# A change to a kernel

A Trainium2 kernel in raw Bass. Each change is traced through the code before it is run; then its result is given, and at the end why.

## The inputs

From the reference program:

~~~python
kernel_name = 'mk_hybrid_d2_jaxref_r8_1127d9'
~~~

The reference program's inputs, by name, type and shape:

~~~text
L0_attn_a_resid_pre: float32 [8, 256, 256]
L0_attn_a_Wq: float32 [2048, 256]
L0_attn_a_Wk: float32 [2048, 256]
L0_attn_a_Wv: float32 [2048, 256]
L0_attn_a_Wo: float32 [256, 2048]
L0_attn_b_attn_norm_w: float32 [256]
L0_attn_b_Wq: float32 [256, 256]
L0_attn_b_Wk: float32 [256, 256]
L0_attn_b_Wv: float32 [256, 256]
L0_attn_b_Wg: float32 [256, 256]
L0_attn_b_Wo: float32 [256, 256]
L0_attn_b_conv_wq: float32 [256, 4]
L0_attn_b_conv_wk: float32 [256, 4]
L0_attn_b_conv_wv: float32 [256, 4]
L0_attn_b_gnorm_w: float32 [32]
L0_attn_b_mlp_norm_w: float32 [256]
L0_attn_b_W_gate: float32 [256, 704]
L0_attn_b_W_down: float32 [352, 256]
L0_ffn_router_w: float32 [16, 256]
L0_ffn_w_gate: float32 [16, 256, 176]
L0_ffn_w_up: float32 [16, 256, 176]
L0_ffn_w_down: float32 [16, 176, 256]
L0_ffn_sh_gate: float32 [256, 704]
L0_ffn_sh_up: float32 [256, 704]
L0_ffn_sh_down: float32 [704, 256]
L0_ffn_sh_gate_w: float32 [256, 1]
L1_attn_a_Wq: float32 [2048, 256]
L1_attn_a_Wk: float32 [2048, 256]
L1_attn_a_Wv: float32 [2048, 256]
L1_attn_a_Wg: float32 [2048, 256]
L1_attn_a_Wo: float32 [256, 2048]
L1_attn_a_Ws1: float32 [16, 256]
L1_attn_a_Ws2: float32 [1024, 16]
L1_attn_a_bs2: float32 [1024]
L1_attn_a_g_norm_weight: float32 [128]
L1_attn_b_norm_w: float32 [256]
L1_attn_b_select_proj_w: float32 [256, 256]
L1_attn_b_select_proj_b: float32 [256]
L1_attn_b_select_gate: float32 [256]
L1_attn_b_x_proj_w: float32 [384, 256]
L1_attn_b_dt_proj_w: float32 [256, 128]
L1_attn_b_dt_proj_b: float32 [256]
L1_attn_b_A_log: float32 [256, 128]
L1_attn_b_D_param: float32 [256]
L1_attn_b_out_proj_w: float32 [256, 256]
L1_ffn_gate_w: float32 [8, 256]
L1_ffn_w1: float32 [8, 176, 256]
L1_ffn_w2: float32 [8, 256, 176]
L1_ffn_w3: float32 [8, 176, 256]
L1_ffn_sw1: float32 [352, 256]
L1_ffn_sw2: float32 [256, 352]
L1_ffn_sw3: float32 [352, 256]
~~~

## The kernel

This version passes the check below. Parts that the changes do not touch are left out, as marked.

~~~python
from contextlib import ExitStack
import numpy as np
import concourse.bass as bass
from concourse import mybir
F32 = mybir.dt.float32
BF16 = mybir.dt.bfloat16
F32R = mybir.dt.float32r
ALU = mybir.AluOpType
ACT = mybir.ActivationFunctionType
AX = mybir.AxisListType.X
P = 128
B, S, D = 8, 256, 256
KC = D // P
TILES = B * S // P
CHUNKS = 4
CT = TILES // CHUNKS
N = CT * P
SEQS = N // S
LN_EPS = 1e-5
CAUSAL = S + P
class Chain:
    def __init__(self, eng, sem, base, per):
        self.eng, self.sem, self.base, self.per, self.k = eng, sem, base, per, 0
    def mark(self, ins):
        ins.then_inc(self.sem, 1)
        self.k += 1
    def wait(self, carrier=None):
# ... lines 28 to 30 left out
    def link(self, ins, carrier=None):
# ... lines 32 to 38 left out
        sb = lambda name, shape, dt=F32: ctx.enter_context(nc.sbuf_tensor(name, shape, dt))
# ... lines 40 to 50 left out
        self.xT = sb("xT", [P, KC, N])
# ... lines 52 to 63 left out
def dve_stats(nc, sh, dve, c, new, chain, var_ready, rstd_ready, kept=None):
    for j in range(CT):
        chain.mark(nc.vector.bn_stats(sh.bn[:, j, :], new[:, j, :]))
    chain.wait(carrier=sh.scratch[:, :])
    for j in range(CT):
        chain.mark(nc.vector.bn_aggr(sh.moments[:, j, :], sh.bn[:, j, :]))
    chain.wait(carrier=sh.scratch[:, :])
# ... lines 71 to 82 left out
        last = nc.vector.tensor_scalar(sh.xn[:, j, :], sh.x[:, bass.ds(c * CT + j, 1), :],
                                       sh.mean[:, bass.ds(c * CT + j, 1)],
                                       sh.rstd[:, bass.ds(c * CT + j, 1)],
                                       ALU.subtract, ALU.mult)
    last.then_inc(xn_ready, 1)
def dve_first_normalised(nc, sh, dve, xn_ready, kept=None, written=None):
# ... lines 89 to 93 left out
def pe_three(nc, bank, highs, lows, start, stop, **kw):
    nc.tensor.matmul(bank, highs[0], highs[1], start=start, stop=False, **kw)
    nc.tensor.matmul(bank, highs[0], lows[1], start=False, stop=False, **kw)
    return nc.tensor.matmul(bank, lows[0], highs[1], start=False, stop=stop, **kw)
def pool_low(nc, value, high, low):
    return nc.gpsimd.tensor_tensor(low, value, high.bitcast(F32), ALU.subtract)
def pe_features(nc, src, ident, banks, done):
    for kc in range(KC):
# ... lines 102 to 104 left out
        last.then_inc(done, 1)
def dve_add_residual(nc, sh, dve, c, out, out_used, kept):
    dve.wait_ge(kept, c)
    nc.vector.tensor_tensor(sh.fresh[:, :, :], sh.x[:, tiles(c), :], out[:, :, :], ALU.add).then_inc(out_used, 1)
    dve.wait_ge(out_used, c + 1)
def pool_carry(nc, sh, i):
    nc.gpsimd.tensor_tensor(sh.pool_scratch[:, i:i + 1], sh.minus_half[:, 0:1], sh.minus_half[:, 0:1], ALU.add)
def stream_late(sp, units, used, load, late_used, late_load):
    def again(c, t, i, target, first=False):
        if target is not None:
            sp.wait_ge(used, c * units + t + 1)
            load(target, i)
        if not first:
            sp.wait_ge(late_used, c * units + t - 1)
        late_load(t, i)
    def chunk(c, first=False, last=False):
        for i in range(2):
            again(c, i, i, i + 2, first)
        with sp.Fori(1, units // 2 - 1) as pair:
            for i in range(2):
                again(c, 2 * pair + i, i, 2 * pair + i + 2)
        for i in range(2):
            again(c, units - 2 + i, i, None if last else i)
    for i in range(2):
        load(i, i)
    chunk(0, first=True)
    with sp.Fori(1, CHUNKS - 1) as c:
        chunk(c)
    chunk(CHUNKS - 1, last=True)
def load_block(nc, sh):
# ... lines 135 to 139 left out
    with nc.Block() as block:
        @block.sync
        def _(sp):
            for c in range(CHUNKS):
                sp.dma_start(sh.x[:, c * CT:(c + 1) * CT, :], xs[:, c * CT:(c + 1) * CT, :]).then_inc(x_in, 16)
                sp.wait_ge(x_in, 16 * (c + 1))
# ... lines 146 to 169 left out
def store_block(nc, sh):
    out_done = sh.sem("out_done")
    with nc.Block() as block:
        @block.sync
        def _(sp):
            sp.dma_start(sh.dram["out"].rearrange("b (h p) d -> p (b h) d", p=P), sh.x[:, 0:TILES, :]).then_inc(out_done, 16)
            sp.wait_ge(out_done, 16)
def l0_attention_block(nc, sh):
    d = sh.dram
    H, DH = 16, 128
    SCALE = float(DH) ** -0.5
    CLIP = 1024.0
    QCOLS = [(0, P), (P, CAUSAL)]
    s = lambda name: sh.sem(f"a0_{name}")
    bias_in = s("bias_in")
# ... lines 185 to 190 stand in the diff
    inv_ready, probs_ready, turned = s("inv_ready"), s("probs_ready"), s("turned")
    probsT_ready = [s(f"probsT_ready{i}") for i in range(SEQS)]
    z_done, z_ready, wo_done = s("z_done"), s("z_ready"), s("wo_done")
    out_used, kept, own, var_ready, rstd_ready = s("out_used"), s("kept"), s("own"), s("var"), s("rstd")
    with ExitStack() as ctx:
        sb = lambda name, shape, dt=F32: ctx.enter_context(nc.sbuf_tensor(f"a0_{name}", shape, dt))
# ... lines 197 to 202 stand in the diff
        clipped = sb("clipped", [P, SEQS, CAUSAL])
        biased = sb("biased", [P, SEQS, CAUSAL])
        top, neg_top = sb("top", [P, SEQS, 2]), sb("neg_top", [P, SEQS, 2])
        sums, inv = sb("sums", [P, SEQS, 2]), sb("inv", [P, SEQS, 2])
        exps = sb("exps", [P, SEQS, CAUSAL])
        probs = sb("probs", [P, SEQS, CAUSAL])
        probsT = sb("probsT", [P, SEQS, CAUSAL])
        z = sb("z", [P, 2, N])
        qb, kb, vb, zb = (ps(f"{n}_bank", [P, N]) for n in "qkvz")
        score = ps("score", [P, SEQS, N])
        out = ps("out", [P, CT, D])
        block = ctx.enter_context(nc.Block())
        @block.sync
        def _(sp):
            def load_w(h, i):
                sp.dma_start(w[:, i, :, :, :].rearrange("p a k m -> p (a k m)"),
                             d["a0_w"][bass.ds(h, 1), :, 0:3 * D].rearrange("a p m -> (a p) m")).then_inc(w_in[i], 16)
            def load_wo(h, i):
                sp.dma_start(wo[:, i, :],
                             d["a0_w"][bass.ds(h, 1), :, 3 * D:4 * D].rearrange("a p m -> (a p) m")).then_inc(wo_in[i], 16)
            stream_late(sp, H, v_done, load_w, wo_done, load_wo)
        @block.tensor
# ... lines 225 to 238 stand in the diff
                for j in range(CT):
                    for kc in range(KC):
                        last = nc.tensor.matmul(vb[:, j * DH:(j + 1) * DH], sh.xT[:, kc, j * P:(j + 1) * P],
                                                w[:, i, 2, kc, :], start=kc == 0, stop=kc == KC - 1)
                last.then_inc(v_done, 1)
            def scores(c, k2, i):
                n = c * H + 2 * k2 + i
                pe.wait_ge(q_ready, n + 1)
                pe.wait_ge(k_ready, n + 1)
                for b in range(SEQS):
                    pe.wait_ge(probsT_ready[b], n)
                    for half in range(2):
                        t0, (c0, c1) = b * S, QCOLS[half]
                        last = nc.tensor.matmul(score[:, b, c0:c1], q[:, t0 + half * P:t0 + (half + 1) * P],
                                                k[:, t0:t0 + (half + 1) * P], start=True, stop=True)
                    last.then_inc(scores_done, 1)
            def turn(c, k2, i):
                n = c * H + 2 * k2 + i
                for b in range(SEQS):
                    pe.wait_ge(probs_ready, 2 * n + b + 1)
                    for blk in range(3):
                        last = nc.tensor.transpose(score[:, b, blk * P:(blk + 1) * P],
                                                   probs[:, b, blk * P:(blk + 1) * P], sh.ident[:, :])
                    last.then_inc(turned, 1)
            def values(c, k2, i):
                n = c * H + 2 * k2 + i
                pe.wait_ge(v_ready, n + 1)
                pe.wait_ge(z_ready, n)
                for b in range(SEQS):
                    pe.wait_ge(probsT_ready[b], n + 1)
                    nc.tensor.matmul(zb[:, b * S:(b + 1) * S], v[:, i, 2 * b, :], probsT[:, b, 0:S],
                                     start=True, stop=False, skip_group_check=True)
# ... lines 271 to 323 stand in the diff
                output(c, H // 2 - 1, 1, last_head=True)
        @block.scalar
        def _(act):
            act.dma_start(bias[:, :, :], d["a0_bias"]).then_inc(bias_in, 16)
            def take_q(c, k2, i):
                n = c * H + 2 * k2 + i
                act.wait_ge(q_done, n + 1)
                act.wait_ge(scores_done, 2 * n)
                nc.scalar.activation(q[:, :], qb[:, :], ACT.Copy, scale=SCALE).then_inc(q_ready, 1)
            def take_k(c, k2, i):
                act.wait_ge(k_done, c * H + 2 * k2 + i + 1)
                nc.scalar.activation(k[:, :], kb[:, :], ACT.Copy).then_inc(k_ready, 1)
            def take_v(c, k2, i):
                n = c * H + 2 * k2 + i
                act.wait_ge(v_done, n + 1)
                nc.scalar.activation(v[:, i, :, :].rearrange("p j e -> p (j e)"), vb[:, :], ACT.Copy).then_inc(v_ready, 1)
            def softmax(c, k2, i, b):
                n = c * H + 2 * k2 + i
                act.wait_ge(top_ready, 2 * n + b + 1)
                act.wait_ge(probs_ready, 2 * n)
                for half in range(2):
                    c0, c1 = QCOLS[half]
                    last = nc.scalar.activation(exps[:, b, c0:c1], biased[:, b, c0:c1], ACT.Exp,
                                                bias=neg_top[:, b, half:half + 1],
                                                accum_out=sums[:, b, half:half + 1])
                last.then_inc(exps_done, 1)
# ... lines 350 to 391 stand in the diff
            LINKS = H * PER_HEAD + STATS_LINKS
            dve.wait_ge(bias_in, 16)
            with dve.Fori(0, CHUNKS) as c:
                with dve.Fori(0, H // 2) as k2:
                    for i in range(2):
                        h = 2 * k2 + i
                        n = c * H + h
                        chain = Chain(dve, own, c * LINKS + h * PER_HEAD, PER_HEAD)
                        for b in range(SEQS):
# ... lines 401 to 406 left out
                            for half in range(2):
                                c0, c1 = QCOLS[half]
                                chain.mark(nc.vector.tensor_reduce(top[:, b, half:half + 1], biased[:, b, c0:c1],
# ... lines 410 to 413 left out
                        for b in range(SEQS):
                            dve.wait_ge(exps_done, 2 * n + b + 1)
                            nc.vector.reciprocal(inv[:, b, :], sums[:, b, :]).then_inc(inv_ready, 1)
                        chain.done()
                        dve.wait_ge(turned, 2 * n + 1)
                        nc.vector.tensor_copy(probsT[:, 0, :], score[:, 0, 0:CAUSAL]).then_inc(probsT_ready[0], 1)
                        dve.wait_ge(z_done, n + 1)
                        nc.vector.tensor_copy(z[:, i, :], zb[:, :]).then_inc(z_ready, 1)
                chain = Chain(dve, own, c * LINKS + H * PER_HEAD, STATS_LINKS)
                dve_normalise(nc, sh, c + 1, xn_ready)
                dve.wait_ge(wo_done, (c + 1) * H)
# ... lines 425 to 428 left out
def ffn_block(nc, sh, tag, weights, router, sel, experts, top, n_tiles, gated):
    R = experts + 1
    T = n_tiles
# ... lines 432 to 438 left out
    xn_ready, xT_banked, xT_ready = s("xn_ready"), s("xT_banked"), s("xT_ready")
# ... lines 440 to 443 left out
    down_done, out_used = s("down_done"), s("out_used")
    own, init, var_ready, rstd_ready = s("own"), s("init"), s("var"), s("rstd")
    kept = s("kept")
    gu_high, gu_low, down_high, down_low = s("gu_high"), s("gu_low"), s("down_high"), s("down_low")
    hidden_high, hidden_low, x_low = s("hidden_high"), s("hidden_low"), s("x_low")
    with ExitStack() as ctx:
        sb = lambda name, shape, dt=F32: ctx.enter_context(nc.sbuf_tensor(f"{tag}_{name}", shape, dt))
# ... lines 451 to 455 left out
        x_h, x_l = sb("x_h", [P, KC, N], F32R), sb("x_l", [P, KC, N], F32R)
# ... lines 457 to 461 left out
        exps = sb("exps", [P, CT, R])
        total = sb("total", [P, CT])
        inv = sb("inv", [P, CT])
        probs = sb("probs", [P, CT, experts + pad])
# ... lines 466 to 478 left out
        turned = bcast[1][:, 0:N // 2].bitcast(BF16)
        block = ctx.enter_context(nc.Block())
        @block.sync
        def _(sp):
            sp.dma_start(rt[:, :, :], router).then_inc(rt_in, 16)
            def load_gate_up(t, i):
                sp.dma_start(gu[:, i, :], weights[bass.ds(t, 1), :, 0:2 * KC * P]
                             .rearrange("a p m -> (a p) m")).then_inc(w_gu_in[i], 16)
            def load_down(t, i):
                sp.dma_start(down[:, i, :],
                             weights[bass.ds(t, 1), :, 2 * KC * P:2 * KC * P + D]
                             .rearrange("a p m -> (a p) m")).then_inc(w_down_in[i], 16)
            stream_late(sp, T, gu_low, load_gate_up, down_low, load_down)
        @block.tensor
        def _(pe):
            def gate_up(c, k, i, first):
                n = c * T + 2 * k + i
                pe.wait_ge(gu_low, n + 1)
                if not first:
                    pe.wait_ge(silu_done, n - 1)
                for a_, bank, done in ((0, gate[i], gate_done), (1, up[i], up_done)):
                    if a_ and not first:
                        pe.wait_ge(act_done, n - 1)
                    for kc in range(KC):
                        cols = slice((a_ * KC + kc) * P, (a_ * KC + kc + 1) * P)
                        last = pe_three(nc, bank[:, :], (gu_h[:, i, cols], x_h[:, kc, :]), (gu_l[:, i, cols], x_l[:, kc, :]),
                                     kc == 0, kc == KC - 1)
                    last.then_inc(done, 1)
            def broadcast(c, k, i, first):
                t = 2 * k + i
                if not first:
                    pe.wait_ge(hidden_done, c * T + t - 1)
                nc.tensor.matmul(bcast[i][:, :], onehot[:, bass.ds(t * P, P)], shares[:, :],
                                 start=True, stop=True).then_inc(bcast_done, 1)
            def project(c, k, i, first=False, last_tile=False):
                n = c * T + 2 * k + i
                pe.wait_ge(down_low, n + 1)
                pe.wait_ge(hidden_low, n + 1)
                if first:
                    pe.wait_ge(out_used, c)
# ... lines 519 to 524 left out
            with pe.Fori(0, CHUNKS) as c:
                pe.wait_ge(xn_ready, c)
                pe.wait_ge(silu_done, c * T)
                pe_features(nc, sh.xn, sh.ident, gate, xT_banked)
                pe.wait_ge(xT_ready, 2 * (c + 1))
                pe.wait_ge(hidden_done, c * T)
# ... lines 531 to 536 left out
                pe.wait_ge(x_low, c + 1)
# ... lines 538 to 559 left out
        def _(act):
            act.dma_start(onehot[:, :], sel).then_inc(hot_in, 16)
            def high_gate_up(c, k, i, first=False):
                act.wait_ge(w_gu_in[i], 16 * (c * PAIRS + k + 1))
                if first:
                    act.wait_ge(up_done, c * T)
                else:
                    act.wait_ge(up_done, c * T + 2 * k + i - 1)
                nc.scalar.activation(gu_h[:, i, :], gu[:, i, :], ACT.Copy).then_inc(gu_high, 1)
            def high_down(c, k, i, first=False):
                act.wait_ge(w_down_in[i], 16 * (c * PAIRS + k + 1))
                if first:
                    act.wait_ge(down_done, c * T)
                else:
                    act.wait_ge(down_done, c * T + 2 * k + i - 1)
                nc.scalar.activation(down_h[:, i, :], down[:, i, :], ACT.Copy).then_inc(down_high, 1)
            def silu(c, k, i, first=False):
                n = c * T + 2 * k + i
                act.wait_ge(gate_done, n + 1)
                if first:
                    act.wait_ge(hidden_done, c * T)
# ... lines 581 to 583 left out
            def high_hidden(c, k, i):
                act.wait_ge(hidden_done, c * T + 2 * k + i + 1)
                nc.scalar.activation(hidden_h[:, i, :], hidden[:, i, :], ACT.Copy).then_inc(hidden_high, 1)
            def step(c, k, i, following=None):
                silu(c, k, i)
                if following:
                    high_gate_up(c, *following)
                high_down(c, k, i)
                high_hidden(c, k, i)
            with act.Fori(0, CHUNKS) as c:
                high_gate_up(c, 0, 0, first=True)
                high_gate_up(c, 0, 1, first=True)
                for kc in range(KC):
                    act.wait_ge(xT_banked, 2 * c + kc + 1)
                    nc.scalar.activation(sh.xT[:, kc, :], gate[kc][:, :], ACT.Copy)
                    nc.scalar.activation(x_h[:, kc, :], gate[kc][:, :], ACT.Copy).then_inc(xT_ready, 1)
                act.wait_ge(shifted, c + 1)
                nc.scalar.activation(exps[:, :, :], logit[:, :, :], ACT.Exp).then_inc(exps_done, 1)
# ... lines 602 to 615 left out
        def _(pool):
            nc.gpsimd.memset(parts[:, :, :], 0.0).then_inc(init, 1)
            nc.gpsimd.memset(probs[:, :, :], -1.0).then_inc(init, 1)
# ... lines 619 to 621 left out
            def low(value, high, out_, high_done, n, done):
                pool.wait_ge(high_done, n)
                pool_low(nc, value, high, out_).then_inc(done, 1)
# ... lines 625 to 628 left out
            def chunk(c, last=False):
                n = c * T
                low_gate_up(n + 2, 0)
                low_gate_up(n + 3, 1)
                low_down(n, 0)
                low_down(n + 1, 1)
                with pool.Fori(1, PAIRS - 1) as pair:
                    for i in range(2):
                        low_gate_up(n + 2 * pair + i + 2, i)
                        low_down(n + 2 * pair + i, i)
                low_down(n + T - 2, 0)
                low_down(n + T - 1, 1)
                if not last:
                    for i in range(2):
                        low_gate_up(n + T + i, i)
                pool_rstd(nc, sh, pool, c, var_ready, rstd_ready)
# ... lines 645 to 650 left out
        def _(dve):
# ... lines 652 to 670 left out
            with dve.Fori(0, CHUNKS) as c:
                chain = Chain(dve, own, c * LINKS, LINKS)
                link = chain.link
                dve.wait_ge(xT_ready, 2 * c + 2)
                nc.vector.tensor_tensor(x_l[:, :, :], sh.xT[:, :, :], x_h[:, :, :].bitcast(F32), ALU.subtract).then_inc(x_low, 1)
# ... lines 676 to 707 left out
                nc.vector.tensor_copy(shares[:, :], turned).then_inc(shares_ready, 1)
# ... lines 709 to 714 left out
                dve.wait_ge(down_done, (c + 1) * T)
# ... lines 716 to 719 left out
def retention_block(nc, sh):
    d = sh.dram
    H, DK, TAPS, EPS, MT = 8, 32, 4, 1e-5, 3
    HT = H // KC
    s = lambda name: sh.sem(f"rt_{name}")
    w_in = [s(f"w_in{i}") for i in range(9)]
    init, xn_ready = s("init"), s("xn_ready")
    sq_done, ms_ready, r_ready, normed = s("sq_done"), s("ms_ready"), s("r_ready"), s("normed")
    xT_banked, xT_ready = s("xT_banked"), s("xT_ready")
# ... lines 729 to 734 left out
    wo_done, h_ready = s("wo_done"), s("h_ready")
    gate_done, act_ready, hidden_ready, down_done = s("gate_done"), s("act_ready"), s("hidden_ready"), s("down_done")
    out_used, kept, own, var_ready, rstd_ready = s("out_used"), s("kept"), s("own"), s("var"), s("rstd")
    with ExitStack() as ctx:
        sb = lambda name, shape, dt=F32: ctx.enter_context(nc.sbuf_tensor(f"rt_{name}", shape, dt))
# ... lines 740 to 755 left out
        turned = sb("turned", [P, 2, KC, N])
# ... lines 757 to 774 left out
        def _(pe):
            def turn(src, bank, done):
                pe_features(nc, src, sh.ident, (bank[:, 0, :], bank[:, 1, :]), done)
            with pe.Fori(0, CHUNKS) as c:
# ... lines 779 to 808 left out
                def scores(h):
                    bank, p0, m = (Bk, C)[h % 2], DK * (h % HT), h // HT
                    if h >= 2:
                        pe.wait_ge(a_ready, c * H + h - 1)
                    for b in range(SEQS):
                        for kb in range(2):
                            t0 = b * S
                            last = nc.tensor.matmul(bank[:, b, kb * S:kb * S + S - kb * P],
                                                    turned[p0:p0 + DK, 1, m, t0 + kb * P:t0 + (kb + 1) * P],
                                                    turned[p0:p0 + DK, 0, m, t0 + kb * P:t0 + S],
                                                    start=True, stop=True, skip_group_check=True)
                    last.then_inc(a_done, 1)
                def values(h):
                    pe.wait_ge(a_ready, c * H + h + 1)
                    for b in range(SEQS):
                        for half in range(2):
                            for kb in range(half + 1):
                                c0 = half * P if kb == 0 else S
                                last = nc.tensor.matmul(token(E)[:, 2 * b + half, h * DK:(h + 1) * DK],
                                                        ad[:, h % 2, b, c0:c0 + P], v[:, 2 * b + kb, h * DK:(h + 1) * DK],
                                                        start=kb == 0, stop=kb == half, skip_group_check=True)
                    if h == H - 1:
                        last.then_inc(o_done, 1)
# ... lines 832 to 865 left out
        def _(act):
            for t, name, in_ in ((gnw, "rt_gnw", 5), (wo, "rt_wo", 6), (w_gate, "rt_w_gate", 7), (w_down, "rt_w_down", 8)):
                act.dma_start(t[:], d[name]).then_inc(w_in[in_], 16)
# ... lines 869 to 877 left out
            act.wait_ge(w_in[0], 16)
            act.wait_ge(init, 1)
            squares_of(sh.xn, 0, 0)
            with act.Fori(0, CHUNKS) as c:
                act.wait_ge(xT_banked, 2 * c + 2)
                for kc in range(KC):
                    last = nc.scalar.activation(sh.xT[:, kc, :], A[:, kc, :], ACT.Copy, scale=cols[:, kc, 12:13])
                    if kc == KC - 1:
                        last.then_inc(xT_ready, 2)
# ... lines 887 to 899 left out
                nc.scalar.activation(flat(v[:, :, :]), E[:, :, :].rearrange("p a t -> p (a t)"), ACT.Copy).then_inc(v_ready, 1)
# ... lines 901 to 904 left out
                nc.scalar.activation(featT[:, :, :].rearrange("p k t -> p (k t)"),
                                     Bk[:, :, :].rearrange("p a t -> p (a t)"), ACT.Copy).then_inc(turned_ready, 1)
# ... lines 907 to 914 left out
                for t, bank in enumerate((A, Bk, C)):
                    act.wait_ge(gate_done, c * MT + t + 1)
                    nc.scalar.activation(act_g[:, t, :], bank[:, 0, :], ACT.Silu).then_inc(act_ready, 1)
        @block.gpsimd
        def _(pool):
            nc.gpsimd.memset(raw[:, :, :, :, :].rearrange("p a m b t -> p (a m b t)"), 0.0).then_inc(init, 1)
            pool.wait_ge(w_in[3], 16)
# ... lines 922 to 938 left out
        def _(dve):
# ... lines 940 to 954 left out
            with dve.Fori(0, CHUNKS) as c:
                chain = Chain(dve, own, c * LINKS, LINKS)
                for a in range(3):
                    dve.wait_ge(raw_ready, 3 * c + a + 1)
                    for i in range(TAPS):
                        for m in range(KC):
                            tap = cols[:, m, a * TAPS + i:a * TAPS + i + 1]
                            shifted = raw[:, a, m, :, i:i + S]
                            if i == 0:
                                ins = nc.vector.tensor_scalar(conv[:, a, m, :, :], shifted, tap, None, ALU.mult)
                            else:
                                ins = nc.vector.scalar_tensor_tensor(out=conv[:, a, m, :, :], in0=shifted, scalar=tap,
# ... lines 967 to 971 left out
                    ins.then_inc(conv_ready, 1)
                for a, bank in enumerate((Bk, C)):
                    dve.wait_ge(swap_done, 2 * c + a + 1)
                    for m in range(KC):
                        ins = nc.vector.tensor_tensor(
# ... lines 977 to 986 left out
                for h in range(H):
                    dve.wait_ge(a_done, c * H + h + 1)
                    bank = (Bk, C)[h % 2]
# ... lines 990 to 1009 left out
                dve.wait_ge(wo_done, c + 1)
# ... lines 1011 to 1016 left out
                for t, bank in enumerate((A, Bk, C)):
                    dve.wait_ge(act_ready, c * MT + t + 1)
                    nc.vector.tensor_tensor(act_g[:, t, :], act_g[:, t, :], bank[:, 1, :], ALU.mult).then_inc(hidden_ready, 1)
# ... lines 1020 to 1029 left out
def l1_attention_block(nc, sh):
    d = sh.dram
    H, DH, M, R = 16, 128, 64, 16
# ... lines 1033 to 1037 left out
    w_in = [s(f"w_in{i}") for i in range(2)]
    wo_in = [s(f"wo_in{i}") for i in range(2)]
    xn_ready, xT_banked, xT_ready = s("xn_ready"), s("xT_banked"), s("xT_ready")
    x_low, w_high, w_low = s("x_low"), s("w_high"), s("w_low")
    low_done, low_ready, init = s("low_done"), s("low_ready"), s("init")
    q_done, k_done, v_done, g_done = s("q_done"), s("k_done"), s("v_done"), s("g_done")
    qk_cosed, qk_swapped, qk_sined, qk_ready = s("qk_cosed"), s("qk_swapped"), s("qk_sined"), s("qk_ready")
    v_ready, tanh_ready, g_ready = s("v_ready"), s("tanh_ready"), s("g_ready")
    slot_done, slot_clipped, es_ready = s("slot_done"), s("slot_clipped"), s("es_ready")
# ... lines 1047 to 1053 left out
    oT_done, oT_ready, wo_done = s("oT_done"), s("oT_ready"), s("wo_done")
    out_used, kept, own, var_ready, rstd_ready = s("out_used"), s("kept"), s("own"), s("var"), s("rstd")
    with ExitStack() as ctx:
        sb = lambda name, shape, dt=F32: ctx.enter_context(nc.sbuf_tensor(f"a1_{name}", shape, dt))
        ps = lambda name, shape: ctx.enter_context(nc.psum_tensor(f"a1_{name}", shape, F32))
        w = sb("w", [P, 2, 4 * D + M])
        w_h, w_l = sb("w_h", [P, 2, 2 * D], F32R), sb("w_l", [P, 2, 2 * D], F32R)
        x_h, x_l = sb("x_h", [P, KC, N], F32R), sb("x_l", [P, KC, N], F32R)
# ... lines 1062 to 1082 left out
        exps = sb("exps", [P, CT, M])
        total, inv = sb("total", [P, CT]), sb("inv", [P, CT])
# ... lines 1085 to 1102 left out
        HH = H // 2
        @block.sync
        def _(sp):
            def load_w(h, i):
                sp.dma_start(w[:, i, :], d["a1_w"][bass.ds(h, 1), :, 0:4 * D + M]
                             .rearrange("a p m -> (a p) m")).then_inc(w_in[i], 16)
            def load_wo(h, i):
                sp.dma_start(wo[:, i, :], d["a1_w"][bass.ds(h, 1), :, 4 * D + M:5 * D + M]
                             .rearrange("a p m -> (a p) m")).then_inc(wo_in[i], 16)
            sp.dma_start(ws1[:, :, :], d["a1_ws1"]).then_inc(const_in[0], 16)
            stream_late(sp, H, slot_done, load_w, wo_done, load_wo)
        @block.tensor
        def _(pe):
            part = lambda w_, i, a_, kc: w_[:, i, a_ * D + kc * P:a_ * D + (kc + 1) * P]
            def project_qk(c, k2, i):
                n = c * H + 2 * k2 + i
                pe.wait_ge(w_low, n + 1)
                for a_, done in ((0, q_done), (1, k_done)):
                    for kc in range(KC):
                        last = pe_three(nc, pair[:, a_, :], (part(w_h, i, a_, kc), x_h[:, kc, :]),
                                        (part(w_l, i, a_, kc), x_l[:, kc, :]), kc == 0, kc == KC - 1)
                    last.then_inc(done, 1)
            def project_tokens(c, k2, i, a_, bank, done, then=None):
                for j in range(CT):
                    if then and j == CT - 1:
                        pe.wait_ge(*then)
                    for kc in range(KC):
                        last = nc.tensor.matmul(bank[:, j * DH:(j + 1) * DH], sh.xT[:, kc, j * P:(j + 1) * P],
                                                part(w, i, a_, kc), start=kc == 0, stop=kc == KC - 1)
                last.then_inc(done, 1)
            def slots(c, k2, i):
# ... lines 1134 to 1137 left out
                last.then_inc(slot_done, 1)
# ... lines 1139 to 1149 left out
            def scores(c, k2, i):
                n = c * H + 2 * k2 + i
                pe.wait_ge(qk_ready, 2 * (n + 1))
                pe.wait_ge(slot_clipped, n + 1)
                pe.wait_ge(esT_ready, n + 1)
                for b in range(SEQS):
                    for kb in range(2):
                        t0 = b * S
                        last = nc.tensor.matmul(ab[:, b, kb * S:kb * S + S - kb * P],
                                                qk[:, 1, t0 + kb * P:t0 + (kb + 1) * P], qk[:, 0, t0 + kb * P:t0 + S],
                                                start=True, stop=True, skip_group_check=True)
                last.then_inc(a_done, 1)
            def key_block(t, b, half, kb):
                c0 = half * P if kb == 0 else S
# ... lines 1164 to 1208 left out
            def output(c, k2, i, first=False, last_head=False):
                n = c * H + 2 * k2 + i
                pe.wait_ge(wo_in[i], 16 * (c * HH + k2 + 1))
                pe.wait_ge(oT_ready, n + 1)
                if first:
                    pe.wait_ge(out_used, c)
                for j in range(CT):
                    last = nc.tensor.matmul(out[:, j, :], oT[:, i, j * P:(j + 1) * P], wo[:, i, :],
                                            start=first and j % 2 == 0, stop=last_head, skip_group_check=True)
                last.then_inc(wo_done, 1)
            def head(c, k2, i, following=None, before=None, first=False):
# ... lines 1220 to 1244 left out
            with pe.Fori(0, CHUNKS) as c:
# ... lines 1246 to 1248 left out
                pe.wait_ge(xT_ready, 2 * (c + 1))
# ... lines 1250 to 1254 left out
                pe.wait_ge(x_low, c + 1)
# ... lines 1256 to 1259 left out
                pe.wait_ge(w_in[0], 16)
# ... lines 1261 to 1275 left out
        def _(act):
            act.dma_start(rope[:, :, :], d["a1_rope"]).then_inc(const_in[1], 16)
            act.dma_start(masks[:, :, :], d["a1_masks"]).then_inc(const_in[2], 16)
            def take_qk(c, k2, i):
                n = c * H + 2 * k2 + i
                act.wait_ge(qk_ready, 2 * n)
                for a_ in range(2):
                    act.wait_ge(qk_cosed, 2 * n + a_ + 1)
                    nc.scalar.activation(swapped[0:64, a_, :], pair[64:P, a_, :], ACT.Copy)
                    nc.scalar.activation(swapped[64:P, a_, :], pair[0:64, a_, :], ACT.Copy).then_inc(qk_swapped, 1)
            def take_v(c, k2, i):
                n = c * H + 2 * k2 + i
                act.wait_ge(v_done, n + 1)
                nc.scalar.activation(v[:, i, :, :].rearrange("p j e -> p (j e)"), vb[:, :], ACT.Copy).then_inc(v_ready, 1)
# ... lines 1290 to 1294 left out
            def exp_slots(c, k2, i):
# ... lines 1296 to 1300 left out
                nc.scalar.activation(esT[:, i, :], esTb, ACT.Copy).then_inc(esT_ready, 1)
            def high(c, k2, i):
                act.wait_ge(w_in[i], 16 * (c * HH + k2 + 1))
                nc.scalar.activation(w_h[:, i, :], w[:, i, 0:2 * D], ACT.Copy).then_inc(w_high, 1)
            def softmax(c, k2, i):
                n = c * H + 2 * k2 + i
                act.wait_ge(shifted, n + 1)
                nc.scalar.activation(exps[:, :, :], ok[:, :, :], ACT.Exp).then_inc(exps_done, 1)
            def take_wT(c, k2, i):
                n = c * H + 2 * k2 + i
                act.wait_ge(wT_done, n + 1)
                nc.scalar.activation(wT[:, :], wTb, ACT.Copy).then_inc(wT_ready, 1)
# ... lines 1313 to 1320 left out
            def take_oT(c, k2, i):
                act.wait_ge(oT_done, c * H + 2 * k2 + i + 1)
                nc.scalar.activation(oT[:, i, :], oTb[:, :], ACT.Copy, scale=gn_half[:, 0:1]).then_inc(oT_ready, 1)
            def head(c, k2, i, following=None, before=None, weights=None):
# ... lines 1325 to 1340 left out
            with act.Fori(0, CHUNKS) as c:
                high(c, 0, 0)
                for kc in range(KC):
                    act.wait_ge(xT_banked, 2 * c + kc + 1)
                    nc.scalar.activation(sh.xT[:, kc, :], pair[:, kc, :], ACT.Copy)
                    nc.scalar.activation(x_h[:, kc, :], pair[:, kc, :], ACT.Copy).then_inc(xT_ready, 1)
                high(c, 0, 1)
                act.wait_ge(low_done, c + 1)
                nc.scalar.activation(low[0:R, :], vb[0:R, :], ACT.Copy).then_inc(low_ready, 1)
# ... lines 1350 to 1363 left out
        def _(pool):
# ... lines 1365 to 1370 left out
            def rotate(c, n):
                for a_ in range(2):
                    pool.wait_ge(qk_swapped, 2 * n + a_ + 1)
                    for b in range(SEQS):
                        last = nc.gpsimd.tensor_tensor(swapped[:, a_, b * S:(b + 1) * S], swapped[:, a_, b * S:(b + 1) * S],
                                                       rope[:, 1, :], ALU.mult)
                    last.then_inc(qk_sined, 1)
            def rms_step(c, n):
                pool.wait_ge(ms_ready, n + 1)
                nc.gpsimd.tensor_tensor(rms[:, :], ms[:, :], sh.minus_half[:, 0:CT], ALU.pow).then_inc(rms_ready, 1)
# ... lines 1381 to 1389 stand in the diff
                with pool.Fori(0, HH - 1) as k2:
                    for i in range(2):
                        n = c * H + 2 * k2 + i
                        low_w(n + 2, i)
                        rms_step(c, n)
                        rotate(c, n + 2)
                rms_step(c, c * H + H - 2)
# ... lines 1397 to 1404 stand in the diff
        @block.vector
        def _(dve):
            def both(v_):
                return v_.rearrange("p (a t) -> p a t", a=1).broadcast_to([P, SEQS, v_.shape[-1]])
            def wide(v_, n_):
                return v_.rearrange("p (j a) -> p j a", a=1).broadcast_to([P, CT, n_])
            def cos_qk(c, n):
                for a_, done in ((0, q_done), (1, k_done)):
                    dve.wait_ge(done, n + 1)
                    nc.vector.tensor_tensor(cosed[:, a_, :].rearrange("p (b t) -> p b t", b=SEQS),
                                            pair[:, a_, :].rearrange("p (b t) -> p b t", b=SEQS),
# ... lines 1416 to 1425 left out
            def take_slots(c, n):
                dve.wait_ge(slot_done, n + 1)
# ... lines 1428 to 1432 left out
            def masked(c, n, bank, dst, mask, done, ready):
                dve.wait_ge(done, n + 1)
                nc.vector.tensor_tensor(dst[:, :, :], bank[:, :, 0:CAUSAL], both(masks[:, mask, :]), ALU.mult).then_inc(ready, 1)
            HEAD_LINKS = 4
            def slot_softmax(c, n, chain):
# ... lines 1438 to 1447 left out
                nc.vector.tensor_tensor(slot_w[:, :, :], exps[:, :, :], wide(inv[:, :], M), ALU.mult).then_inc(w_ready, 1)
            def mean_square(c, n):
                dve.wait_ge(squares_done, n + 1)
                nc.vector.tensor_scalar(ms[:, :], squares[:, :], 1.0 / DH, EPS, ALU.mult, ALU.add).then_inc(ms_ready, 1)
# ... lines 1452 to 1459 left out
            def head(c, h, i, following=True, before=True):
# ... lines 1461 to 1482 left out
            with dve.Fori(0, CHUNKS) as c:
# ... lines 1484 to 1499 left out
                dve.wait_ge(wo_done, (c + 1) * H)
# ... lines 1501 to 1504 left out
def ssm_block(nc, sh):
# ... lines 1506 to 1510 left out
    w_in = [s(f"w_in{i}") for i in range(7)]
    a_ready, bias_ready = s("a_ready"), s("bias_ready")
    xn_ready, sq_done, ms_ready, r_ready, normed = s("xn_ready"), s("sq_done"), s("ms_ready"), s("r_ready"), s("normed")
    turned, xT_ready, hsT_ready = s("turned"), s("xT_ready"), s("hsT_ready")
# ... lines 1515 to 1521 left out
    y_ready, proj_out, out_used, kept = s("y_ready"), s("proj_out"), s("out_used"), s("kept")
    own, var_ready, rstd_ready = s("own"), s("var"), s("rstd")
    with ExitStack() as ctx:
        sb = lambda name, shape, dt=F32: ctx.enter_context(nc.sbuf_tensor(f"ss_{name}", shape, dt))
# ... lines 1526 to 1561 left out
        def _(sp):
            for n_, (t, name) in enumerate(((cols, "ss_cols"), (a_log, "ss_a_log"), (w_sel, "ss_w_sel"), (w_xp, "ss_w_xp"))):
                sp.dma_start(t[:], d[name]).then_inc(w_in[n_], 16)
            with sp.Fori(0, CHUNKS) as c:
                for bc in range(2):
                    sp.wait_ge(split_ready, 2 * c + bc + 1)
# ... lines 1568 to 1572 left out
        def _(pe):
            pe.sem_inc(added, 2)
            with pe.Fori(0, CHUNKS) as c:
                pe.wait_ge(normed, c + 1)
                pe_features(nc, normal, sh.ident, (rows[:, 0, :], rows[:, 1, :]), turned)
                pe.wait_ge(xT_ready, c + 1)
                pe.wait_ge(w_in[2], 16)
# ... lines 1580 to 1584 left out
                pe.wait_ge(out_used, c)
# ... lines 1586 to 1593 left out
                pe.wait_ge(w_in[3], 16)
# ... lines 1595 to 1597 left out
                pe.wait_ge(w_in[5], 16)
# ... lines 1599 to 1602 left out
                pe.wait_ge(w_in[4], 16)
# ... lines 1604 to 1637 left out
                pe.wait_ge(w_in[6], 16)
# ... lines 1639 to 1644 left out
        def _(act):
            for n_, (t, name) in enumerate(((onehot, "ss_onehot"), (w_dt, "ss_w_dt"), (w_out, "ss_w_out"))):
                act.dma_start(t[:], d[name]).then_inc(w_in[4 + n_], 16)
# ... lines 1648 to 1857 left out
def rope_table(width):
    half = width // 2
# ... lines 1860 to 1906 left out
        sh = Shared(nc, ctx, d)
# ... lines 1908 to 1934 left out
~~~

## The check

Each version is built for the chip and then run in the instruction-level simulator with its race detector on. The run must end, and the outputs must be finite and agree with the reference within bounds. A version can fail by a data race, a semaphore race, a deadlock, NaN or inf, wrong values, a read of memory that it has not written, or a refusal by the build. The simulator fills memory that was never written with NaN and refuses most reads of bytes that still belong to an earlier tile. The race detector takes semaphore waits and drains, with what follows from them, as order. Queue order serves between TensorE's matmuls and transposes, except in the row-tile case below; on another engine it does not order a compute instruction's write after an earlier compute instruction's read, whatever the distance. It also counts as data races, when nothing orders them, two engines on one PSUM bank and 32-partition quadrant, reads included; two matmuls from different row tiles of one tiling mode into one bank and quadrant; and two Pool instructions in which different Q7 cores both read or both write the same 16 partitions, the cores being counted from each operand's start partition. A wait on an engine's compute instruction covers its earlier compute instructions. Most reads of SBUF or PSUM bytes last written under another tensor's name are refused, padding included.

## Change 1, to the kernel above

~~~diff
--- before.py
+++ after.py
@@ -185,6 +185,7 @@
     w_in = [s(f"w_in{i}") for i in range(2)]
     wo_in = [s(f"wo_in{i}") for i in range(2)]
     xn_ready, xT_banked, xT_ready = s("xn_ready"), s("xT_banked"), s("xT_ready")
+    x_low, w_high, w_low = s("x_low"), s("w_high"), s("w_low")
     q_done, k_done, v_done = s("q_done"), s("k_done"), s("v_done")
     q_ready, k_ready, v_ready = s("q_ready"), s("k_ready"), s("v_ready")
     scores_done, top_ready, exps_done = s("scores_done"), s("top_ready"), s("exps_done")
@@ -197,6 +198,8 @@
         ps = lambda name, shape: ctx.enter_context(nc.psum_tensor(f"a0_{name}", shape, F32))
         bias = sb("bias", [P, H, CAUSAL])
         w = sb("w", [P, 2, 3, KC, DH])
+        w_h, w_l = (sb(f"w_{n}", [P, 2, 2, KC, DH], F32R) for n in "hl")
+        x_h, x_l = (sb(f"x_{n}", [P, KC, N], F32R) for n in "hl")
         wo = sb("wo", [P, 2, D])
         q, k = sb("q", [P, N]), sb("k", [P, N])
         v = sb("v", [P, 2, CT, DH])
@@ -225,14 +228,14 @@
         def _(pe):
             def project_qk(c, k2, i):
                 n = c * H + 2 * k2 + i
-                pe.wait_ge(w_in[i], 16 * (c * (H // 2) + k2 + 1))
+                pe.wait_ge(w_low, n + 1)
                 pe.wait_ge(q_ready, n)
                 for a, bank, done in ((0, qb, q_done), (1, kb, k_done)):
                     if a == 1:
                         pe.wait_ge(k_ready, n)
                     for kc in range(KC):
-                        last = nc.tensor.matmul(bank[:, :], w[:, i, a, kc, :], sh.xT[:, kc, :],
-                                                start=kc == 0, stop=kc == KC - 1)
+                        last = pe_three(nc, bank[:, :], (w_h[:, i, a, kc, :], x_h[:, kc, :]),
+                                        (w_l[:, i, a, kc, :], x_l[:, kc, :]), kc == 0, kc == KC - 1)
                     last.then_inc(done, 1)
             def project_v(c, k2, i):
                 pe.wait_ge(v_ready, c * H + 2 * k2 + i)
@@ -271,53 +274,43 @@
                     last = nc.tensor.matmul(zb[:, b * S + P:(b + 1) * S], v[:, i, 2 * b + 1, :],
                                             probsT[:, b, S:CAUSAL], start=False, stop=True, skip_group_check=True)
                 last.then_inc(z_done, 1)
-            def output(c, k2, i, first=False, last_head=False):
-                n = c * H + 2 * k2 + i
-                pe.wait_ge(wo_in[i], 16 * (c * (H // 2) + k2 + 1))
-                pe.wait_ge(z_ready, n + 1)
-                if first:
-                    pe.wait_ge(out_used, c)
-                for j in range(CT):
+            def output(c, k2, i, js=range(CT), first=False, last_head=False):
+                n = c * H + 2 * k2 + i
+                if 0 in js:
+                    pe.wait_ge(wo_in[i], 16 * (c * (H // 2) + k2 + 1))
+                    pe.wait_ge(z_ready, n + 1)
+                    if first:
+                        pe.wait_ge(out_used, c)
+                for j in js:
                     last = nc.tensor.matmul(out[:, j, :], z[:, i, j * P:(j + 1) * P], wo[:, i, :],
                                             start=first and j % 2 == 0, stop=last_head, skip_group_check=True)
-                last.then_inc(wo_done, 1)
+                if CT - 1 in js:
+                    last.then_inc(wo_done, 1)
+            def step(c, head, following, before=None, first=False):
+                project_qk(c, *following)
+                project_v(c, *following)
+                if before:
+                    output(c, *before, js=(0, 1), first=first)
+                turn(c, *head)
+                if before:
+                    output(c, *before, js=(2, 3), first=first)
+                values(c, *head)
+                scores(c, *following)
             with pe.Fori(0, CHUNKS) as c:
                 pe.wait_ge(xn_ready, c)
                 pe_features(nc, sh.xn, sh.ident, (qb, kb), xT_banked)
                 pe.wait_ge(xT_ready, 2 * (c + 1))
+                pe.wait_ge(w_in[0], 16 * (c * (H // 2) + 1))
+                project_v(c, 0, 0)
+                pe.wait_ge(x_low, c + 1)
                 project_qk(c, 0, 0)
-                project_v(c, 0, 0)
                 scores(c, 0, 0)
-                project_qk(c, 0, 1)
-                project_v(c, 0, 1)
-                turn(c, 0, 0)
-                values(c, 0, 0)
-                scores(c, 0, 1)
-                project_qk(c, 1, 0)
-                project_v(c, 1, 0)
-                turn(c, 0, 1)
-                output(c, 0, 0, first=True)
-                values(c, 0, 1)
-                scores(c, 1, 0)
+                step(c, (0, 0), (0, 1))
+                step(c, (0, 1), (1, 0), before=(0, 0), first=True)
                 with pe.Fori(1, H // 2 - 1) as k2:
-                    project_qk(c, k2, 1)
-                    project_v(c, k2, 1)
-                    turn(c, k2, 0)
-                    output(c, k2 - 1, 1)
-                    values(c, k2, 0)
-                    scores(c, k2, 1)
-                    project_qk(c, k2 + 1, 0)
-                    project_v(c, k2 + 1, 0)
-                    turn(c, k2, 1)
-                    output(c, k2, 0)
-                    values(c, k2, 1)
-                    scores(c, k2 + 1, 0)
-                project_qk(c, H // 2 - 1, 1)
-                project_v(c, H // 2 - 1, 1)
-                turn(c, H // 2 - 1, 0)
-                output(c, H // 2 - 2, 1)
-                values(c, H // 2 - 1, 0)
-                scores(c, H // 2 - 1, 1)
+                    step(c, (k2, 0), (k2, 1), before=(k2 - 1, 1))
+                    step(c, (k2, 1), (k2 + 1, 0), before=(k2, 0))
+                step(c, (H // 2 - 1, 0), (H // 2 - 1, 1), before=(H // 2 - 2, 1))
                 output(c, H // 2 - 1, 0)
                 turn(c, H // 2 - 1, 1)
                 values(c, H // 2 - 1, 1)
@@ -350,42 +343,75 @@
             def take_probsT(c, k2, i):
                 act.wait_ge(turned, 2 * (c * H + 2 * k2 + i) + 2)
                 nc.scalar.activation(probsT[:, 1, :], score[:, 1, 0:CAUSAL], ACT.Copy).then_inc(probsT_ready[1], 1)
-            def step(c, head, following):
+            def high(c, k2, i):
+                act.wait_ge(w_in[i], 16 * (c * (H // 2) + k2 + 1))
+                nc.scalar.activation(w_h[:, i, :, :, :].rearrange("p a k m -> p (a k m)"),
+                                     w[:, i, 0:2, :, :].rearrange("p a k m -> p (a k m)"), ACT.Copy).then_inc(w_high, 1)
+            def step(c, head, following, weights=None):
                 softmax(c, *head, 0)
                 take_q(c, *following)
                 softmax(c, *head, 1)
                 take_k(c, *following)
                 take_v(c, *following)
+                if weights:
+                    high(c, *weights)
                 take_probsT(c, *head)
             with act.Fori(0, CHUNKS) as c:
+                high(c, 0, 0)
                 for kc, bank in enumerate((qb, kb)):
                     act.wait_ge(xT_banked, 2 * c + kc + 1)
-                    nc.scalar.activation(sh.xT[:, kc, :], bank[:, :], ACT.Copy).then_inc(xT_ready, 1)
+                    nc.scalar.activation(sh.xT[:, kc, :], bank[:, :], ACT.Copy)
+                    nc.scalar.activation(x_h[:, kc, :], bank[:, :], ACT.Copy).then_inc(xT_ready, 1)
+                high(c, 0, 1)
+                take_v(c, 0, 0)
                 take_q(c, 0, 0)
                 take_k(c, 0, 0)
-                take_v(c, 0, 0)
-                step(c, (0, 0), (0, 1))
-                with act.Fori(1, H // 2) as k2:
-                    for (pk, pi), (nk, ni) in (((k2 - 1, 1), (k2, 0)), ((k2, 0), (k2, 1))):
-                        step(c, (pk, pi), (nk, ni))
+                step(c, (0, 0), (0, 1), (1, 0))
+                with act.Fori(1, H // 2 - 1) as k2:
+                    step(c, (k2 - 1, 1), (k2, 0), (k2, 1))
+                    step(c, (k2, 0), (k2, 1), (k2 + 1, 0))
+                step(c, (H // 2 - 2, 1), (H // 2 - 1, 0), (H // 2 - 1, 1))
+                step(c, (H // 2 - 1, 0), (H // 2 - 1, 1))
                 softmax(c, H // 2 - 1, 1, 0)
                 softmax(c, H // 2 - 1, 1, 1)
                 take_probsT(c, H // 2 - 1, 1)
         @block.gpsimd
         def _(pool):
-            with pool.Fori(0, CHUNKS) as c:
-                with pool.Fori(0, H) as h:
-                    n = c * H + h
-                    for b in range(SEQS):
-                        pool.wait_ge(inv_ready, 2 * n + b + 1)
-                        pool.wait_ge(turned, 2 * n)
-                        pool_carry(nc, sh, b)
-                        for half in range(2):
-                            c0, c1 = QCOLS[half]
-                            last = nc.gpsimd.tensor_scalar(probs[:, b, c0:c1], exps[:, b, c0:c1],
-                                                           inv[:, b, half:half + 1], 1.0, ALU.mult, ALU.mult)
-                        last.then_inc(probs_ready, 1)
+            def low_w(n, i):
+                pool.wait_ge(w_high, n + 1)
+                pool_low(nc, w[:, i, 0:2, :, :].rearrange("p a k m -> p (a k m)"),
+                         w_h[:, i, :, :, :].rearrange("p a k m -> p (a k m)"),
+                         w_l[:, i, :, :, :].rearrange("p a k m -> p (a k m)")).then_inc(w_low, 1)
+            def low_x(c):
+                pool.wait_ge(xT_ready, 2 * c + 2)
+                pool_low(nc, sh.xT[:, :, :], x_h[:, :, :], x_l[:, :, :]).then_inc(x_low, 1)
+            def normalise(n):
+                for b in range(SEQS):
+                    pool.wait_ge(inv_ready, 2 * n + b + 1)
+                    pool.wait_ge(turned, 2 * n)
+                    pool_carry(nc, sh, b)
+                    for half in range(2):
+                        c0, c1 = QCOLS[half]
+                        ins = nc.gpsimd.tensor_scalar(probs[:, b, c0:c1], exps[:, b, c0:c1],
+                                                      inv[:, b, half:half + 1], 1.0, ALU.mult, ALU.mult)
+                    ins.then_inc(probs_ready, 1)
+            def chunk(c, last=False):
+                low_w(c * H + 1, 1)
+                with pool.Fori(0, H // 2 - 1) as k2:
+                    for i in range(2):
+                        normalise(c * H + 2 * k2 + i)
+                        low_w(c * H + 2 * k2 + i + 2, i)
+                for i in range(2):
+                    normalise(c * H + H - 2 + i)
+                if not last:
+                    low_w((c + 1) * H, 0)
+                    low_x(c + 1)
                 pool_rstd(nc, sh, pool, c, var_ready, rstd_ready)
+            low_w(0, 0)
+            low_x(0)
+            with pool.Fori(0, CHUNKS - 1) as c:
+                chunk(c)
+            chunk(CHUNKS - 1, last=True)
         @block.vector
         def _(dve):
             PER_HEAD = SEQS * 4
@@ -1381,9 +1407,10 @@
             def low_w(n, i):
                 pool.wait_ge(w_high, n + 1)
                 pool_low(nc, w[:, i, 0:2 * D], w_h[:, i, :], w_l[:, i, :]).then_inc(w_low, 1)
-            def chunk(c, last=False):
+            def low_x(c):
                 pool.wait_ge(xT_ready, 2 * c + 2)
                 pool_low(nc, sh.xT[:, :, :], x_h[:, :, :], x_l[:, :, :]).then_inc(x_low, 1)
+            def chunk(c, last=False):
                 low_w(c * H + 1, 1)
                 rotate(c, c * H)
                 rotate(c, c * H + 1)
@@ -1397,8 +1424,10 @@
                 rms_step(c, c * H + H - 1)
                 if not last:
                     low_w((c + 1) * H, 0)
+                    low_x(c + 1)
                 pool_rstd(nc, sh, pool, c, var_ready, rstd_ready)
             low_w(0, 0)
+            low_x(0)
             with pool.Fori(0, CHUNKS - 1) as c:
                 chunk(c)
             chunk(CHUNKS - 1, last=True)
~~~

### Trace

1. Hunks in order.
 - a0 gains semaphores `x_low`, `w_high`, `w_low`.
 - a0 gains F32R buffers `w_h`, `w_l`, `x_h`, `x_l` in SBUF.
 - `project_qk` waits on `w_low` instead of `w_in[i]` and issues `pe_three`.
 - `output` gains `js`. A PE `step` replaces the written-out heads. At the chunk start `project_v(c, 0, 0)` moves ahead of `project_qk(c, 0, 0)`, behind a new `w_in[0]` wait.
 - ACT gains `high`, a second copy into `x_h`, and `take_v` ahead of `take_q` for head 0.
 - Pool gains `low_w` and `low_x`; the softmax scaling becomes `normalise`.
 - In l1, `low_x` moves from the start of `chunk(c)` to the end of the previous chunk, with `low_x(0)` ahead of the loop.

2. Space and operands. `w_h` and `w_l` are 2·2·2·128·4 = 4096 bytes a partition each, and `x_h`, `x_l` are 2·512·4 = 4096 each, so 16 KiB in all. The printed a0 buffers come to about 65 KiB before that. The sum over `Shared` cannot be formed, but growth is small against roughly 208 KiB. PSUM is unchanged: four one-bank tiles, `score` two banks, `out` two. The Pool operands are all SBUF, and `high` writes F32R from ACT before `pe_three` reads it. Nothing here is illegal.

3. First writers. `x_h` is written by ACT before `xT_ready`; `x_l` by `low_x` after `pool.wait_ge(xT_ready, 2 * c + 2)`; PE waits `pe.wait_ge(x_low, c + 1)`. `w_h` comes from `high`, `w_l` from `low_w`, and PE waits `w_low >= n + 1`. Every new name is written before its read.

4. Reuse of `w_h` and `w_l`. In `step(c, (0, 0), (0, 1), (1, 0))` ACT runs `take_k` for head 1, which waits `k_done >= 2`, and then `high(c, 1, 0)` rewrites slot 0. Head 0's matmuls precede head 1's on PE, so they are finished; `low_w(0, 0)` was awaited by PE through `w_low >= 1`, so its read of `w_h` is finished too. `low_w(2, 0)` waits `w_high >= 3`, which carries the same order to `w_l`. This closes for middle heads by the same numbers, and for the last heads as `high` reaches head 15.

5. Counts. `w_high` rises once per head: heads 0 and 1 at the chunk start, 2 in the first step, 3 to 14 in the loop k2 = 1..6 (`(k2, 1)` and `(k2 + 1, 0)`), 15 in the step after it, for 16 a chunk. `low_w` covers 1, then 2..15 in the loop of seven trips, then 16 for the next chunk. `w_low` therefore matches `n + 1`.

6. Can Pool stall at `low_x(c + 1)` before `pool_rstd`? It needs ACT's copies of chunk c + 1, hence `xT_banked`, hence PE past `xn_ready >= c + 1`. DVE issues `dve_normalise(nc, sh, c + 1, xn_ready)` before `dve.wait_ge(wo_done, (c + 1) * H)`, so it depends neither on this chunk's rstd nor on the last output. PE waits for Pool only at `x_low` in chunk c + 1, and `low_x` stands ahead of `pool_rstd`. No cycle shows in a0. In l1 the corresponding `xn_ready` lines are left out.

7. Now `w` itself, which gained two readers, `high` and `low_w`, on engines that did not read it before. It is overwritten by the sync queue: `stream_late(sp, H, v_done, load_w, wo_done, load_wo)`. In `again`, `sp.wait_ge(used, c * units + t + 1)` precedes `load(target, i)`. With c = 0, t = 0 the wait is `v_done >= 1`, and then head 2 is loaded over all of `w[:, 0]`, planes 0 to 2. Does `v_done >= 1` imply that `low_w(0, 0)` has finished reading `w[:, 0, 0:2]`?

8. For a general head it does: in `step`, `project_qk(following)` precedes `project_v(following)`, and the former waits `w_low >= n + 1`. Head 1 gives `w_low >= 2` before `v_done = 2`, so slot 1's reload is covered.

9. For head 0 the order is reversed. PE does: features, `pe.wait_ge(xT_ready, 2 * (c + 1))`, `pe.wait_ge(w_in[0], 16 * (c * (H // 2) + 1))`, `project_v(c, 0, 0)`, and only then `x_low` and the `w_low` wait inside `project_qk`. So `v_done = 1` rests on `xT_ready >= 2`, `w_in[0] >= 16` and `v_ready >= 0`. `xT_ready` comes from ACT after `high(c, 0, 0)`, so ACT's read of `w` is covered. Is Pool's?

10. ACT's path to `xT_ready` waits on `w_in[0]` and `xT_banked` only, with no Pool semaphore. Pool's `low_w(0, 0)` waits `w_high >= 1` and signals `w_low`, which nobody has awaited yet. For this load `again` runs with `first=True`, so there is no `late_used` wait either; the two prior loads on sync add none. The DMA write into `w[:, 0, 0:2]` and Pool's read as `value` in `nc.gpsimd.tensor_tensor(low, value, high.bitcast(F32), ALU.subtract)` are therefore unordered.

11. Does chunk 1 order it otherwise? `low_w(16, 0)` waits `w_high >= 17`, and the reload of slot 0 with head 2 waits `v_done >= 17`, whose PE prefix holds `xT_ready >= 4` and `w_in[0] >= 144`. The extra `late_used` wait is `wo_done >= c * units - 1 = 15`, which belongs to the previous chunk and stands after the load. The same gap repeats. The old code had only PE reading `w`, with `project_qk` ahead of `project_v`, so `v_done` covered everything.

12. Remaining places. `take_v(c, 0, 0)` writes `v` slot 0 after `v_done`, and the preceding chunk's `values` are earlier on PE, so that closes. `output` split by `js` keeps j = 0 first and raises `wo_done` only with j = 3, so counts stay at one per head; the `start` for j = 0 and 2 falls on separate banks of `out`. In l1, `low_x(c + 1)` rereads `x_h` only after `xT_ready`, and PE still waits `x_low`.

13. Timing could let Pool's 512-element subtraction end well before the DMA lands, since PE must first pass the transposes and copies. The Trainium skill says the engines run in parallel and synchronize only through semaphores, and the detector counts order by waits, not by elapsed time. The finding of steps 9 to 11 holds on every schedule and appears in the first chunk of a0. The forecast is a data race between the sync queue's reload of `w[:, 0]` and Pool's `low_w` for head 0 of a chunk.

Verdict before the run: it fails with a data race (chance of passing: 7 in 100).

### Result

The version failed with a data race.

~~~text
RaceCondition: Single-core race (core 0)
WRITE(a0_w) without proper synchronization with prior op READ(a0_w) which is Pool instruction #22, but this WRITE is only synchronized with Pool instructions through #21. The current op is SDMA packets on HWDGE queue of SP (qSPDynamicHW) engines 0,1,2,3,4,5,6,7,8,9,10,11,12,13,14,15 (#6 on engine 0).
Prior Instruction I-1112 :  PL TensorTensor wait:S[a0_w_high]>=1 out=[dt.float32r@a0_w_l_set:[[1024, 128], [1, 512]]] in=[dt.float32@a0_w_set:[[1536, 128], [1, 512]], dt.float32@a0_w_h_set:[[1024, 128], [1, 512]]] op=AluOpType.subtract  update:S[a0_w_low]++1
Current Instruction I-196 :  SP DMACopy wait:S[a0_v_done]>=1 out=[dt.float32@a0_w_set:[[1536, 128], [1, 768]]] in=[dt.float32@in_a0_w_set+262144:[[1024, 128], [1, 768]]] queue=qSPDynamicHW mode=Copy oob_is_err=True cce_op=AluOpType.bypass single_packet=False ant_dge_precooked=True  update:S[a0_w_in0]+=16
~~~

## Trying a fix

Steps 7 to 11 found this. The message's `WRITE(a0_w)` is sync's reload of slot 0 behind `a0_v_done` >= 1; its Pool #22, behind `a0_w_high` >= 1, is `low_w(0, 0)`. The repair must put `w_low` before head 0's `project_v` on PE, so that `v_done` covers Pool's read in each chunk.

~~~diff
--- before.py
+++ after.py
@@ -302,4 +302,5 @@
                 pe.wait_ge(xT_ready, 2 * (c + 1))
                 pe.wait_ge(w_in[0], 16 * (c * (H // 2) + 1))
+                pe.wait_ge(w_low, c * H + 1)
                 project_v(c, 0, 0)
                 pe.wait_ge(x_low, c + 1)
~~~

`v_done` of head 0 now follows `w_low >= c * H + 1`, hence both `high` and `low_w` on slot 0, before sync reloads it. Later heads already have this order. Pool's `low_w` for head 0 needs only ACT's `high`, which needs only the weights' DMA, so the earlier wait closes no cycle and changes no count. The residual risk is a fault that the first one hid, most likely in l1's moved `low_x`, whose surroundings are partly left out. Chance of passing: 88 in 100.

The patched version passed the check.

The pass confirms the order that the wait adds, and shows no second fault in the simulator; the patched version was not run on a chip. It cures the fault. It gives up the overlap of head 0's `project_v` with Pool's `low_w`. "must put" is too strong: sync could wait on `w_low` itself. "needs only ACT's `high`, which needs only the weights' DMA" is false after chunk 0: that `low_w` also queues behind Pool's `normalise`, and that `high` behind ACT's work on the earlier chunk.

## Why change 1 failed

The waits and explicit drains ahead of a buffer's reuse must together stand behind all of its readers on the compute engines. In the passing kernel only PE read `w`, with `project_qk` ahead of `project_v`, so `v_done` covered every read. The change made Pool a reader too, and head 0's `project_v` raised `v_done` before PE had waited for Pool's read.

The rule comes from the Trainium skill's architecture page: engines synchronize only through semaphores, and unsynced concurrent access is a real hazard. Results on a chip can therefore be wrong, though Pool would likely finish first (not run).

The trace in hindsight. The forecast was right, and for the reported cause. Steps 7 to 10 decided it.

Step 2 is false in "about 65 KiB": the printed a0 buffers sum to 60480 bytes, about 59 KiB; the 16 KiB of growth is right.

Step 6 is false in "PE waits for Pool only at `x_low`": PE also waits `w_low` in `project_qk` and `probs_ready` in `turn`. Its l1 part rested on left-out lines.

Step 11's chunk 1 numbers hold (17, 4, 144, 15), but the message shows only chunk 0's pair. The patched version's pass leaves no deadlock in the reordered Pool work under the simulator.

To carry over. When a change gives a streamed buffer a reader on another engine, or reorders the producer of its reuse semaphore, check for the first unit of each chunk, separately from the steady loop, that the waits ahead of the reload together stand behind every reader.
